# Move the x transpose off TensorE: block-permuted DMA loads plus VectorE 32×32 transposes into an SBUF staging tile, with the semaphores reworked

A Trainium2 kernel in raw Bass, reviewed for correctness before it was run.

## The reference

~~~python
import numpy as np
import jax
import jax.numpy as jnp
def _softmax(x, axis=-1):
    return jax.nn.softmax(x, axis=axis)
def _gelu(x):
    return jax.nn.gelu(x, approximate=True)
def _silu(x):
    return jax.nn.silu(x)
def _sigmoid(x):
    return jax.nn.sigmoid(x)
def _layernorm(x, axis=-1, eps=1e-05):
    m = jnp.mean(x, axis=axis, keepdims=True)
    v = jnp.var(x, axis=axis, keepdims=True)
    return (x - m) / jnp.sqrt(v + eps)
def _scatter_add(tgt, idx, src, axis=0):
    return tgt.at[idx].add(src)
def _segment_sum(src, seg, n):
    return jax.ops.segment_sum(src, seg, n)
kernel_name = 'mk_adj_resnorm_d1_adj_r2_9a4e15'
def setup_inputs(seed: int=0):
    np.random.seed(seed)
    _w = jnp.asarray
    def _rec_inputs():
        import jax
        import jax.numpy as jnp
        _gk = jax.random.key(seed)
        x = 7.22e-05 + 1 * jax.random.normal(jax.random.fold_in(_gk, 1), (128, 128, 512), jnp.float32)
        _a = jax.random.bernoulli(jax.random.fold_in(_gk, 2), 0.03125, (128, 128, 128))
        _a = jnp.logical_or(_a, jnp.eye(128, dtype=bool))
        adj = _a.astype(jnp.int32)
        return (x, adj)
    x, adj = _rec_inputs()
    def _L0_gnn_setup():
        import jax, jax.numpy as jnp
        import numpy as np
        import math
        D_MODEL = 512
        N_HEADS = 16
        D_HEAD = D_MODEL // N_HEADS
        B, S = (4, 1024)
        key = jax.random.key(seed)
        ks = jax.random.split(key, 10)
        x = jax.random.normal(ks[0], (B, S, D_MODEL), dtype=jnp.float32)
        mask = jax.random.randint(ks[1], (B, S, S), 0, 2, dtype=jnp.int32)
        eye = jnp.eye(S, dtype=jnp.int32)[None]
        mask = jnp.maximum(mask, eye)
        std = 1.0 / math.sqrt(D_MODEL)
        Wq = jax.random.normal(ks[2], (D_MODEL, D_MODEL), dtype=jnp.float32) * std
        Wk = jax.random.normal(ks[3], (D_MODEL, D_MODEL), dtype=jnp.float32) * std
        Wv = jax.random.normal(ks[4], (D_MODEL, D_MODEL), dtype=jnp.float32) * std
        Wo = jax.random.normal(ks[5], (D_MODEL, D_MODEL), dtype=jnp.float32) * std
        bq = jnp.zeros((D_MODEL,), dtype=jnp.float32)
        bk = jnp.zeros((D_MODEL,), dtype=jnp.float32)
        bv = jnp.zeros((D_MODEL,), dtype=jnp.float32)
        bo = jnp.zeros((D_MODEL,), dtype=jnp.float32)
        return {'x': x, 'mask': mask, 'Wq': Wq, 'bq': bq, 'Wk': Wk, 'bk': bk, 'Wv': Wv, 'bv': bv, 'Wo': Wo, 'bo': bo}
    _L0_gnn_all = _L0_gnn_setup()
    _L0_gnn_in = {k: v for k, v in _L0_gnn_all.items() if k in ('Wq', 'bq', 'Wk', 'bk', 'Wv', 'bv', 'Wo', 'bo')}
    del _L0_gnn_all
    return {'x': x, 'adj': adj, 'L0_gnn_Wq': _L0_gnn_in['Wq'], 'L0_gnn_bq': _L0_gnn_in['bq'], 'L0_gnn_Wk': _L0_gnn_in['Wk'], 'L0_gnn_bk': _L0_gnn_in['bk'], 'L0_gnn_Wv': _L0_gnn_in['Wv'], 'L0_gnn_bv': _L0_gnn_in['bv'], 'L0_gnn_Wo': _L0_gnn_in['Wo'], 'L0_gnn_bo': _L0_gnn_in['bo']}
def reference(x, adj, L0_gnn_Wq, L0_gnn_bq, L0_gnn_Wk, L0_gnn_bk, L0_gnn_Wv, L0_gnn_bv, L0_gnn_Wo, L0_gnn_bo):
    import jax
    import jax.numpy as jnp
    def _L0_gnn_ref(x, mask, Wq, bq, Wk, bk, Wv, bv, Wo, bo):
        import jax, jax.numpy as jnp
        import numpy as np
        import math
        D_MODEL = 512
        N_HEADS = 16
        D_HEAD = D_MODEL // N_HEADS
        B, S = (4, 1024)
        b, s, _ = x.shape
        scale = 1.0 / math.sqrt(D_HEAD)
        def heads(t):
            return t.reshape(b, s, N_HEADS, D_HEAD).transpose(0, 2, 1, 3)
        q = heads(x @ Wq + bq)
        k = heads(x @ Wk + bk)
        v = heads(x @ Wv + bv)
        scores = jnp.einsum('bhqd,bhkd->bhqk', q, k) * scale
        scores = jnp.where(mask[:, None] == 0, -jnp.inf, scores)
        attn = jax.nn.softmax(scores, axis=-1)
        out = jnp.einsum('bhqk,bhkd->bhqd', attn, v)
        out = out.transpose(0, 2, 1, 3).reshape(b, s, D_MODEL)
        return out @ Wo + bo
    x = _layernorm(x + _L0_gnn_ref(x, adj, L0_gnn_Wq, L0_gnn_bq, L0_gnn_Wk, L0_gnn_bk, L0_gnn_Wv, L0_gnn_bv, L0_gnn_Wo, L0_gnn_bo), axis=-1)
    return x
_drawn_inputs = setup_inputs
def setup_inputs(seed=0):
    import zlib
    import numpy as np
    out = dict(_drawn_inputs(seed))
    spreads = {'L0_gnn_bq': (0.0, 0.1),
     'L0_gnn_bk': (0.0, 0.1),
     'L0_gnn_bv': (0.0, 0.1),
     'L0_gnn_bo': (0.0, 0.1)}
    factors = {}
    for name, (base, spread) in spreads.items():
        noise = np.random.default_rng([zlib.crc32(name.encode()), seed]).standard_normal(out[name].shape)
        drawn = base * np.exp(spread * noise) if base else spread * noise
        out[name] = jnp.asarray(drawn.astype(out[name].dtype))
    for name, factor in factors.items():
        out[name] = (out[name] * factor).astype(out[name].dtype)
    return out
~~~

## The kernel before

This version passed the check below.

~~~python
from contextlib import ExitStack
import concourse.bass as bass
from concourse import mybir
ALU = mybir.AluOpType
ACT = mybir.ActivationFunctionType
F32 = mybir.dt.float32
F32R = mybir.dt.float32r
I32 = mybir.dt.int32
AX_X = mybir.AxisListType.X
P = 128
GB = 4
ROUND = 8
DH = 32
MASKED = -3.0e38
EPS = 1e-5
def gnn_attention(nc, x, adj, Wq, bq, Wk, bk, Wv, bv, Wo, bo, out):
    NB, S, D = x.shape
    KC = D // P
    H = D // DH
    HC = H // KC
    TOK = GB * S
    SCALE = float(DH) ** -0.5
    assert S == P and KC == GB == HC == 4 and NB % ROUND == 0
    FIRST, LAST = -ROUND, NB + 1
    BODY = 3
    ROUNDS = (NB - ROUND - BODY) // ROUND
    TAIL = BODY + ROUND * ROUNDS
    with ExitStack() as ctx:
        def sb(name, shape, dt=F32):
            return ctx.enter_context(nc.sbuf_tensor(name, shape, dt))
        def bank(name, shape):
            return ctx.enter_context(nc.psum_tensor(name, shape, F32))
        def sem(name):
            return ctx.enter_context(nc.semaphore(name))
        w_hi = [sb(f"w{w}_hi", [P, KC, D], F32R) for w in "qkvo"]
        w_lo = [sb(f"w{w}_lo", [P, KC, D], F32R) for w in "qkvo"]
        x_in = [sb(f"x_in{i}", [P, GB, D]) for i in range(2)]
        xT_hi = [sb(f"xT_hi{i}", [P, KC, TOK], F32R) for i in range(2)]
        xT_lo = [sb(f"xT_lo{i}", [P, KC, TOK], F32R) for i in range(2)]
        qT = [sb(f"qT{i}", [P, KC, TOK]) for i in range(2)]
        kT = [sb(f"kT{i}", [P, KC, TOK]) for i in range(2)]
        v = sb("v", [P, ROUND, D])
        probs = [sb(f"probs{i}", [P, H, S]) for i in range(2)]
        probsT = sb("probsT", [P, H, S])
        oT_hi = sb("oT_hi", [P, KC, S], F32R)
        oT_lo = sb("oT_lo", [P, KC, S], F32R)
        rows = sb("rows", [P, 4, D])
        adj_in = [sb(f"adj_in{i}", [P, GB, S], I32) for i in range(2)]
        mask_add = sb("mask_add", [P, 2, S])
        ident = sb("ident", [P, P])
        bq_col = sb("bq_col", [P, KC])
        bq_scaled = sb("bq_scaled", [P, KC])
        bk_col = sb("bk_col", [P, KC])
        bv_all = sb("bv_all", [P, D])
        bo_all = sb("bo_all", [P, D])
        neg_max = sb("neg_max", [P, 2, H])
        exp_sum = sb("exp_sum", [P, 2, H])
        inv_sum = sb("inv_sum", [P, 2, H])
        moments = sb("moments", [P, 2, 6])
        mean_var = sb("mean_var", [P, 2, 2])
        var_eps = sb("var_eps", [P, 2])
        rstd = sb("rstd", [P, 2])
        minus_half = sb("minus_half", [P, 1])
        eps = sb("eps", [P, 1])
        scores = bank("scores", [P, HC, KC * S])
        pT_bank = [bank(f"pT_bank{i}", [P, HC * S]) for i in range(2)]
        bank_a = bank("bank_a", [P, D])
        bank_b = bank("bank_b", [P, D])
        w_loaded = [sem(f"w{w}_loaded") for w in "qkvo"]
        consts_loaded = sem("consts_loaded")
        x_loaded = [sem(f"x_loaded{i}") for i in range(2)]
        adj_loaded = [sem(f"adj_loaded{i}") for i in range(2)]
        rows_loaded = [sem(f"rows_loaded{i}") for i in range(4)]
        rows_stored = [sem(f"rows_stored{i}") for i in range(4)]
        cleared = sem("cleared")
        ident_ready = sem("ident_ready")
        w_hi_ready = sem("w_hi_ready")
        w_lo_ready = sem("w_lo_ready")
        bq_ready = sem("bq_ready")
        xT_done, xT_hi_ready, xT_lo_ready = sem("xT_done"), sem("xT_hi_ready"), sem("xT_lo_ready")
        q_done, q_ready = sem("q_done"), sem("q_ready")
        k_done, k_ready = sem("k_done"), sem("k_ready")
        v_done, v_ready = sem("v_done"), sem("v_ready")
        scores_done, masked, mask_ready = sem("scores_done"), sem("masked"), sem("mask_ready")
        o_done, o_hi_ready, o_lo_ready = sem("o_done"), sem("o_hi_ready"), sem("o_lo_ready")
        y_done, y_added, bo_added = sem("y_done"), sem("y_added"), sem("bo_added")
        moments_ready, mean_ready = sem("moments_ready"), sem("mean_ready")
        var_ready, rstd_ready, normed = sem("var_ready"), sem("rstd_ready"), sem("normed")
        max_ready, exp_ready = sem("max_ready"), sem("exp_ready")
        inv_ready, probs_ready = sem("inv_ready"), sem("probs_ready")
        pT_done, pT_ready = sem("pT_done"), sem("pT_ready")
        class Step:
            def __init__(self, n, u):
                self.n, self.u = n, u
                self.peeled = isinstance(n, int)
            def has(self, ahead):
                return not self.peeled or 0 <= ROUND * self.n + self.u + ahead < NB
            def slot(self, ahead, slots):
                return (self.u + ahead) % slots
            def group(self, ahead):
                return (self.u + ahead) // GB % 2
            def fills(self, ahead, slots):
                return (ROUND // slots) * self.n + (self.u + ahead) // slots + 1
            def batch(self, ahead):
                return ROUND * self.n + (self.u + ahead)
        def wait(eng, semaphore, step, ahead, per=1, more=0):
            if step.peeled:
                upto = per * step.batch(ahead) + (more if per > 1 else 1)
                upto = min(upto, per * NB)
                if upto > 0:
                    eng.wait_ge(semaphore, upto)
            else:
                eng.wait_ge(semaphore, per * ROUND * step.n + (per * (step.u + ahead) + (more if per > 1 else 1)))
        def run(eng, do_step):
            for s in range(FIRST, BODY):
                do_step(Step(s // ROUND, s % ROUND))
            with eng.Fori(0, ROUNDS) as n:
                for u in range(BODY, BODY + ROUND):
                    do_step(Step(n, u))
            for s in range(TAIL, LAST + 1):
                do_step(Step(s // ROUND, s % ROUND))
        block = ctx.enter_context(nc.Block())
        @block.sync
        def _(sp):
            staging = [probs[0], probs[1], probsT, rows]
            sp.dma_start(x_in[0][:], x[0:GB].rearrange("b t d -> t b d")).then_inc(x_loaded[0], 16)
            sp.dma_start(bq_col[:], bq.rearrange("(c p) -> p c", p=P),
                         allow_slow_non_contiguous=True).then_inc(consts_loaded, 16)
            sp.dma_start(bk_col[:], bk.rearrange("(c p) -> p c", p=P),
                         allow_slow_non_contiguous=True).then_inc(consts_loaded, 16)
            sp.dma_start(bv_all[:], bv.partition_broadcast(P)).then_inc(consts_loaded, 16)
            sp.dma_start(bo_all[:], bo.partition_broadcast(P)).then_inc(consts_loaded, 16)
            def load_weight(w, dram):
                flat = staging[w][:].rearrange("p a b -> p (a b)").rearrange("p (c n) -> p c n", c=KC)
                sp.dma_start(flat, dram.rearrange("(c p) n -> p c n", p=P)).then_inc(w_loaded[w], 16)
            load_weight(0, Wq)
            def step(st):
                u = st.u
                if st.has(-3):
                    slot = st.slot(-3, 4)
                    wait(sp, normed, st, -3)
                    sp.dma_start(out[bass.ds(st.batch(-3), 1)].rearrange("b t d -> t (b d)"),
                                 rows[:, slot, :]).then_inc(rows_stored[slot], 16)
                if st.has(0):
                    slot = st.slot(0, 4)
                    if not st.peeled or st.batch(0) >= 4:
                        sp.wait_ge(rows_stored[slot], 16 * (st.fills(0, 4) - 1))
                    else:
                        sp.wait_ge(w_lo_ready, 4)
                    sp.dma_start(rows[:, slot, :],
                                 x[bass.ds(st.batch(0), 1)].rearrange("b t d -> t (b d)")
                                 ).then_inc(rows_loaded[slot], 16)
                if u % GB == 0 and st.has(12):
                    g = st.group(12)
                    wait(sp, xT_done, st, 7)
                    sp.dma_start(x_in[g][:], x[bass.ds(st.batch(12), GB)].rearrange("b t d -> t b d")
                                 ).then_inc(x_loaded[g], 16)
                if st.peeled and st.batch(0) == FIRST:
                    for w, dram in ((1, Wk), (2, Wv), (3, Wo)):
                        load_weight(w, dram)
                if u % GB == 0 and st.has(4):
                    g = st.group(4)
                    wait(sp, mask_ready, st, -1)
                    sp.dma_start(adj_in[g][:], adj[bass.ds(st.batch(4), GB)].rearrange("b q k -> q b k")
                                 ).then_inc(adj_loaded[g], 16)
            run(sp, step)
            for slot in range(4):
                b = NB - 4 + slot
                if b == NB - 1:
                    sp.wait_ge(normed, NB)
                    sp.dma_start(out[b:b + 1].rearrange("b t d -> t (b d)"),
                                 rows[:, slot, :]).then_inc(rows_stored[slot], 16)
            for slot in range(4):
                sp.wait_ge(rows_stored[slot], 16 * (NB // 4))
        @block.gpsimd
        def _(pool):
            nc.gpsimd.memset(ident[:], 0.0).then_inc(cleared, 1)
            nc.gpsimd.memset(minus_half[:], -0.5).then_inc(cleared, 1)
            nc.gpsimd.memset(eps[:], EPS).then_inc(cleared, 1)
            pool.wait_ge(cleared, 3)
            nc.gpsimd.affine_select(out=ident[:], in_=ident[:], compare_op=ALU.not_equal, fill=1.0, base=0,
                                    pattern=[[-1, P]], channel_multiplier=1).then_inc(ident_ready, 1)
            pool.wait_ge(consts_loaded, 64)
            def step(st):
                if st.has(1):
                    if st.u % GB == GB - 1:
                        pool.wait_ge(adj_loaded[st.group(1)], 16 * st.fills(1, ROUND))
                    wait(pool, masked, st, -1)
                if st.has(-1):
                    slot = st.slot(-1, 4)
                    pool.wait_ge(rows_loaded[slot], 16 * st.fills(-1, 4))
                    nc.gpsimd.tensor_tensor(rows[:, slot, :], rows[:, slot, :], bo_all[:],
                                            ALU.add).then_inc(bo_added, 1)
                if st.has(1):
                    nc.gpsimd.tensor_scalar(mask_add[:, st.slot(1, 2), :],
                                            adj_in[st.group(1)][:, st.slot(1, GB), :],
                                            0.0, MASKED, ALU.is_equal, ALU.mult).then_inc(mask_ready, 1)
                if st.has(-2):
                    two = st.slot(-2, 2)
                    wait(pool, mean_ready, st, -2)
                    nc.gpsimd.tensor_tensor(var_eps[:, two:two + 1], mean_var[:, two, 1:2], eps[:],
                                            ALU.add).then_inc(var_ready, 1)
                    wait(pool, var_ready, st, -2)
                    nc.gpsimd.tensor_tensor(rstd[:, two:two + 1], var_eps[:, two:two + 1], minus_half[:],
                                            ALU.pow).then_inc(rstd_ready, 1)
            run(pool, step)
        @block.scalar
        def _(act):
            staging = [probs[0], probs[1], probsT, rows]
            def weight_hi(w):
                act.wait_ge(w_loaded[w], 16)
                nc.scalar.activation(w_hi[w][:].rearrange("p c n -> p (c n)"),
                                     staging[w][:].rearrange("p a b -> p (a b)"),
                                     ACT.Copy).then_inc(w_hi_ready, 1)
                if w == 0:
                    act.wait_ge(bq_ready, 1)
            def exps(st, ahead, c):
                two = st.slot(ahead, 2)
                wait(act, max_ready, st, ahead, per=4, more=c + 1)
                for h in range(HC * c, HC * (c + 1)):
                    last = nc.scalar.activation(probs[two][:, h, :], probs[two][:, h, :], ACT.Exp,
                                                bias=neg_max[:, two, h:h + 1],
                                                accum_out=exp_sum[:, two, h:h + 1])
                last.then_inc(exp_ready, 1)
            def probsT_out(st, c):
                wait(act, pT_done, st, -1, per=4, more=c + 1)
                nc.scalar.activation(probsT[:, HC * c:HC * (c + 1), :].rearrange("p h q -> p (h q)"),
                                     pT_bank[c % 2][:], ACT.Copy).then_inc(pT_ready, 1)
            def step(st):
                chunk = st.u % GB
                if st.has(-2):
                    wait(act, o_done, st, -2)
                    nc.scalar.activation(oT_hi[:].rearrange("p c q -> p (c q)"), bank_a[:],
                                         ACT.Copy).then_inc(o_hi_ready, 1)
                if st.has(-1):
                    if not st.has(3):
                        exps(st, -1, 2)
                    exps(st, -1, 3)
                if st.has(8):
                    wait(act, xT_done, st, 8)
                    nc.scalar.activation(xT_hi[st.group(8)][:, chunk, :], bank_a[:],
                                         ACT.Copy).then_inc(xT_hi_ready, 1)
                if st.peeled and st.batch(0) == -GB - 1:
                    weight_hi(0)
                if st.peeled and st.batch(0) == -GB:
                    weight_hi(1)
                if st.has(4):
                    wait(act, q_done, st, 4)
                    nc.scalar.activation(qT[st.group(4)][:, chunk, :], bank_b[:], ACT.Identity,
                                         bias=bq_scaled[:, chunk:chunk + 1], scale=SCALE).then_inc(q_ready, 1)
                elif st.has(-1):
                    for c in range(KC):
                        probsT_out(st, c)
                if st.peeled and st.batch(0) == -GB:
                    weight_hi(2)
                    weight_hi(3)
                if st.has(0):
                    exps(st, 0, 0)
                if st.has(-1) and st.has(4):
                    probsT_out(st, 0)
                    probsT_out(st, 1)
                if st.has(0):
                    exps(st, 0, 1)
                if st.has(4):
                    wait(act, k_done, st, 4)
                    nc.scalar.activation(kT[st.group(4)][:, chunk, :], bank_a[:], ACT.Identity,
                                         bias=bk_col[:, chunk:chunk + 1]).then_inc(k_ready, 1)
                if st.has(-1) and st.has(4):
                    probsT_out(st, 2)
                    probsT_out(st, 3)
                if st.has(0) and st.has(4):
                    exps(st, 0, 2)
            run(act, step)
        @block.vector
        def _(dve):
            staging = [probs[0], probs[1], probsT, rows]
            dve.wait_ge(consts_loaded, 64)
            nc.vector.tensor_scalar(bq_scaled[:], bq_col[:], SCALE, None, ALU.mult).then_inc(bq_ready, 1)
            def weight_lo(w):
                dve.wait_ge(w_hi_ready, w + 1)
                nc.vector.tensor_tensor(w_lo[w][:].rearrange("p c n -> p (c n)"),
                                        staging[w][:].rearrange("p a b -> p (a b)"),
                                        w_hi[w][:].bitcast(F32).rearrange("p c n -> p (c n)"),
                                        ALU.subtract).then_inc(w_lo_ready, 1)
            def maxima(st, c):
                two = st.slot(0, 2)
                nc.vector.tensor_reduce(neg_max[:, two, HC * c:HC * (c + 1)],
                                        probs[two][:, HC * c:HC * (c + 1), :], axis=AX_X, op=ALU.max,
                                        negate=True).then_inc(max_ready, 1)
            def normalise(st, ahead, c):
                two = st.slot(ahead, 2)
                heads = slice(HC * c, HC * (c + 1))
                wait(dve, exp_ready, st, ahead, per=4, more=c + 1)
                nc.vector.reciprocal(inv_sum[:, two, heads], exp_sum[:, two, heads]).then_inc(inv_ready, 1)
                wait(dve, inv_ready, st, ahead, per=4, more=c + 1)
                nc.vector.tensor_tensor(probs[two][:, heads, :], probs[two][:, heads, :],
                                        inv_sum[:, two, heads].unsqueeze(2).broadcast_to([P, HC, S]),
                                        ALU.mult).then_inc(probs_ready, 1)
            def step(st):
                chunk, two = st.u % GB, st.slot(0, 2)
                slot, half = st.slot(-2, 4), st.slot(-2, 2)
                if st.has(-2):
                    wait(dve, o_hi_ready, st, -2)
                    nc.vector.tensor_tensor(oT_lo[:].rearrange("p c q -> p (c q)"), bank_a[:],
                                            oT_hi[:].bitcast(F32).rearrange("p c q -> p (c q)"),
                                            ALU.subtract).then_inc(o_lo_ready, 1)
                if st.has(-1):
                    normalise(st, -1, 2)
                    normalise(st, -1, 3)
                if st.has(-2):
                    wait(dve, y_done, st, -2)
                    wait(dve, bo_added, st, -2)
                    nc.vector.tensor_tensor(rows[:, slot, :], bank_b[:], rows[:, slot, :],
                                            ALU.add).then_inc(y_added, 1)
                    wait(dve, y_added, st, -2)
                    nc.vector.bn_stats(moments[:, half, :], rows[:, slot, :]).then_inc(moments_ready, 1)
                if st.has(0):
                    wait(dve, scores_done, st, 0)
                    wait(dve, mask_ready, st, 0)
                    if st.has(-2):
                        wait(dve, moments_ready, st, -2)
                    nc.vector.tensor_tensor(
                        probs[two][:].rearrange("p (c j) k -> p j c k", j=HC),
                        scores[:].rearrange("p j (c k) -> p j c k", c=KC),
                        mask_add[:, two, :].unsqueeze(1).unsqueeze(1).broadcast_to([P, HC, KC, S]),
                        ALU.add).then_inc(masked, 1)
                elif st.has(-2):
                    wait(dve, moments_ready, st, -2)
                if st.has(-2):
                    nc.vector.bn_aggr(mean_var[:, half, :], moments[:, half, :]).then_inc(mean_ready, 1)
                if st.has(8):
                    wait(dve, xT_hi_ready, st, 8)
                    nc.vector.tensor_tensor(xT_lo[st.group(8)][:, chunk, :], bank_a[:],
                                            xT_hi[st.group(8)][:, chunk, :].bitcast(F32),
                                            ALU.subtract).then_inc(xT_lo_ready, 1)
                if st.peeled and st.batch(0) == -GB - 1:
                    weight_lo(0)
                if st.peeled and st.batch(0) == -GB:
                    for w in range(1, 4):
                        weight_lo(w)
                if st.has(0):
                    wait(dve, masked, st, 0)
                    for c in range(KC):
                        maxima(st, c)
                if st.has(-2):
                    wait(dve, rstd_ready, st, -2)
                    nc.vector.tensor_scalar(rows[:, slot, :], rows[:, slot, :], mean_var[:, half, 0:1],
                                            rstd[:, half:half + 1], ALU.subtract, ALU.mult).then_inc(normed, 1)
                if st.has(0):
                    normalise(st, 0, 0)
                    normalise(st, 0, 1)
                if st.has(4):
                    wait(dve, v_done, st, 4)
                    nc.vector.tensor_tensor(v[:, st.slot(4, ROUND), :], bank_b[:], bv_all[:],
                                            ALU.add).then_inc(v_ready, 1)
            run(dve, step)
        @block.tensor
        def _(pe):
            pe.wait_ge(ident_ready, 1)
            def three_passes(dst, left, right):
                for c in range(KC):
                    for a, b in ((0, 0), (0, 1), (1, 0)):
                        last = nc.tensor.matmul(dst, left[a](c), right[b](c), start=(c == 0 and a == b),
                                                stop=(c == KC - 1 and a == 1))
                return last
            def scores_of(st, chunks):
                cols = slice(st.u % GB * P, (st.u % GB + 1) * P)
                for c in chunks:
                    for j in range(HC):
                        rows_j = slice(DH * j, DH * (j + 1))
                        last = nc.tensor.matmul(scores[:, j, c * S:(c + 1) * S],
                                                qT[st.group(0)][rows_j, c, cols],
                                                kT[st.group(0)][rows_j, c, cols],
                                                start=True, stop=True, tile_position=(DH * j, 0))
                return last
            def probs_transposed(st, c):
                two = st.slot(-1, 2)
                wait(pe, probs_ready, st, -1, per=4, more=c + 1)
                wait(pe, pT_ready, st, -1, per=4, more=c - 1)
                for j in range(HC):
                    last = nc.tensor.transpose(pT_bank[c % 2][:, j * S:(j + 1) * S],
                                               probs[two][:, HC * c + j, :], ident[:])
                last.then_inc(pT_done, 1)
            def step(st):
                chunk = st.u % GB
                cols = slice(chunk * P, (chunk + 1) * P)
                g = st.group(4)
                if st.has(0):
                    if chunk == 0:
                        wait(pe, q_ready, st, 3)
                        wait(pe, k_ready, st, 3)
                    wait(pe, masked, st, -1)
                    scores_of(st, (0, 1))
                if st.has(-2):
                    if st.peeled and st.batch(-2) == 0:
                        pe.wait_ge(w_lo_ready, 4)
                    wait(pe, o_lo_ready, st, -2)
                    wait(pe, v_ready, st, 3)
                    wait(pe, y_added, st, -3)
                    three_passes(bank_b[:], [lambda c: oT_hi[:, c, :], lambda c: oT_lo[:, c, :]],
                                 [lambda c: w_hi[3][:, c, :], lambda c: w_lo[3][:, c, :]]).then_inc(y_done, 1)
                if st.has(0):
                    scores_of(st, (2, 3)).then_inc(scores_done, 1)
                if st.has(8):
                    if chunk == 0:
                        pe.wait_ge(x_loaded[st.group(8)], 16 * st.fills(8, ROUND))
                    if st.has(-2):
                        wait(pe, o_lo_ready, st, -2)
                    else:
                        wait(pe, k_ready, st, 3)
                        wait(pe, xT_lo_ready, st, 7)
                    for b in range(GB):
                        last = nc.tensor.transpose(bank_a[:, b * S:(b + 1) * S],
                                                   x_in[st.group(8)][:, b, cols], ident[:])
                    last.then_inc(xT_done, 1)
                if st.has(4):
                    if chunk == 0:
                        wait(pe, xT_lo_ready, st, 7)
                    if st.peeled and st.batch(4) == 0:
                        pe.wait_ge(w_lo_ready, 1)
                    wait(pe, y_added, st, -2)
                    wait(pe, v_ready, st, 3)
                    three_passes(bank_b[:], [lambda c: w_hi[0][:, c, cols], lambda c: w_lo[0][:, c, cols]],
                                 [lambda c: xT_hi[g][:, c, :], lambda c: xT_lo[g][:, c, :]]).then_inc(q_done, 1)
                if st.has(-1):
                    probs_transposed(st, 0)
                    probs_transposed(st, 1)
                if st.has(4):
                    wait(pe, xT_lo_ready, st, 8)
                    if st.peeled and st.batch(4) == 0:
                        pe.wait_ge(w_lo_ready, 2)
                    three_passes(bank_a[:], [lambda c: w_hi[1][:, c, cols], lambda c: w_lo[1][:, c, cols]],
                                 [lambda c: xT_hi[g][:, c, :], lambda c: xT_lo[g][:, c, :]]).then_inc(k_done, 1)
                if st.has(-1):
                    probs_transposed(st, 2)
                    probs_transposed(st, 3)
                if st.has(4):
                    wait(pe, q_ready, st, 4)
                    if st.peeled and st.batch(4) == 0:
                        pe.wait_ge(w_lo_ready, 3)
                    three_passes(bank_b[:], [lambda c: xT_hi[g][:, c, cols], lambda c: xT_lo[g][:, c, cols]],
                                 [lambda c: w_hi[2][:, c, :], lambda c: w_lo[2][:, c, :]]).then_inc(v_done, 1)
                if st.has(-1):
                    wait(pe, k_ready, st, 4)
                    wait(pe, v_ready, st, -1)
                    for c in range(KC):
                        wait(pe, pT_ready, st, -1, per=4, more=c + 1)
                        for j in range(HC):
                            h = HC * c + j
                            last = nc.tensor.matmul(bank_a[DH * j:DH * (j + 1), c * S:(c + 1) * S],
                                                    v[:, st.slot(-1, ROUND), DH * h:DH * (h + 1)],
                                                    probsT[:, h, :], start=True, stop=True,
                                                    tile_position=(0, DH * j))
                    last.then_inc(o_done, 1)
            run(pe, step)
_INS = ['x', 'adj', 'L0_gnn_Wq', 'L0_gnn_bq', 'L0_gnn_Wk', 'L0_gnn_bk', 'L0_gnn_Wv', 'L0_gnn_bv',
        'L0_gnn_Wo', 'L0_gnn_bo']
def kernel(**inputs):
    import numpy as _np
    import concourse.bacc as _bacc
    from concourse import mybir as _mybir
    from concourse.bass_utils import run_bass_kernel_spmd as _run
    nc = _bacc.Bacc("TRN2", target_bir_lowering=False, num_devices=1)
    arrays, args = {}, []
    for name in _INS:
        a = _np.ascontiguousarray(inputs[name])
        arrays[f"in_{name}_dram"] = a
        args.append(nc.dram_tensor(f"in_{name}_dram", a.shape, _mybir.dt.from_np(a.dtype), kind="ExternalInput").ap())
    shape = arrays["in_x_dram"].shape
    args.append(nc.dram_tensor("out_dram", shape, _mybir.dt.float32, kind="ExternalOutput").ap())
    gnn_attention(nc, *args)
    r = _run(nc, [arrays], core_ids=[0])
    return r.results[0]["out_dram"]
~~~

## The change

The change takes the four per-step TensorE transposes of `x` away, and with them their use of `bank_a`. The DMA places 32×32 blocks of `x` so that one VectorE block transpose of `x_in[:, chunk, :]` yields a full feature-major chunk in `xT_raw`, which ScalarE and VectorE then split into `xT_hi` and `xT_lo`. `x_in` shrinks to a single buffer refilled chunk by chunk, with one load semaphore per chunk. PE then needs only the attention-output hand-off before it writes the K projection into `bank_a`.

~~~diff
--- before.py
+++ after.py
@@ -33,9 +33,10 @@
         def sem(name):
             return ctx.enter_context(nc.semaphore(name))
         w_hi = [sb(f"w{w}_hi", [P, KC, D], F32R) for w in "qkvo"]
         w_lo = [sb(f"w{w}_lo", [P, KC, D], F32R) for w in "qkvo"]
-        x_in = [sb(f"x_in{i}", [P, GB, D]) for i in range(2)]
+        x_in = sb("x_in", [P, KC, TOK])
+        xT_raw = sb("xT_raw", [P, TOK])
         xT_hi = [sb(f"xT_hi{i}", [P, KC, TOK], F32R) for i in range(2)]
         xT_lo = [sb(f"xT_lo{i}", [P, KC, TOK], F32R) for i in range(2)]
         qT = [sb(f"qT{i}", [P, KC, TOK]) for i in range(2)]
         kT = [sb(f"kT{i}", [P, KC, TOK]) for i in range(2)]
@@ -67,9 +68,9 @@
         bank_a = bank("bank_a", [P, D])
         bank_b = bank("bank_b", [P, D])
         w_loaded = [sem(f"w{w}_loaded") for w in "qkvo"]
         consts_loaded = sem("consts_loaded")
-        x_loaded = [sem(f"x_loaded{i}") for i in range(2)]
+        x_loaded = [sem(f"x_loaded{i}") for i in range(KC)]
         adj_loaded = [sem(f"adj_loaded{i}") for i in range(2)]
         rows_loaded = [sem(f"rows_loaded{i}") for i in range(4)]
         rows_stored = [sem(f"rows_stored{i}") for i in range(4)]
         cleared = sem("cleared")
@@ -122,9 +123,15 @@
         block = ctx.enter_context(nc.Block())
         @block.sync
         def _(sp):
             staging = [probs[0], probs[1], probsT, rows]
-            sp.dma_start(x_in[0][:], x[0:GB].rearrange("b t d -> t b d")).then_inc(x_loaded[0], 16)
+            def load_x(batch, c):
+                blocks = x[bass.ds(batch, GB)].rearrange("b (k t) (c q f) -> c q t (b k) f", t=DH, q=HC, f=DH)
+                for q in range(HC):
+                    sp.dma_start(x_in[DH * q:DH * (q + 1), c, :].rearrange("t (b f) -> t b f", f=DH),
+                                 blocks[c, q]).then_inc(x_loaded[c], 16)
+            for c in range(KC):
+                load_x(0, c)
             sp.dma_start(bq_col[:], bq.rearrange("(c p) -> p c", p=P),
                          allow_slow_non_contiguous=True).then_inc(consts_loaded, 16)
             sp.dma_start(bk_col[:], bk.rearrange("(c p) -> p c", p=P),
                          allow_slow_non_contiguous=True).then_inc(consts_loaded, 16)
@@ -149,13 +156,11 @@
                         sp.wait_ge(w_lo_ready, 4)
                     sp.dma_start(rows[:, slot, :],
                                  x[bass.ds(st.batch(0), 1)].rearrange("b t d -> t (b d)")
                                  ).then_inc(rows_loaded[slot], 16)
-                if u % GB == 0 and st.has(12):
-                    g = st.group(12)
-                    wait(sp, xT_done, st, 7)
-                    sp.dma_start(x_in[g][:], x[bass.ds(st.batch(12), GB)].rearrange("b t d -> t b d")
-                                 ).then_inc(x_loaded[g], 16)
+                if st.has(12 - u % GB):
+                    wait(sp, xT_done, st, 8)
+                    load_x(st.batch(12 - u % GB), u % GB)
                 if st.peeled and st.batch(0) == FIRST:
                     for w, dram in ((1, Wk), (2, Wv), (3, Wo)):
                         load_weight(w, dram)
                 if u % GB == 0 and st.has(4):
@@ -236,10 +241,12 @@
                     if not st.has(3):
                         exps(st, -1, 2)
                     exps(st, -1, 3)
                 if st.has(8):
+                    if chunk == 0:
+                        wait(act, v_done, st, 3)
                     wait(act, xT_done, st, 8)
-                    nc.scalar.activation(xT_hi[st.group(8)][:, chunk, :], bank_a[:],
+                    nc.scalar.activation(xT_hi[st.group(8)][:, chunk, :], xT_raw[:],
                                          ACT.Copy).then_inc(xT_hi_ready, 1)
                 if st.peeled and st.batch(0) == -GB - 1:
                     weight_hi(0)
                 if st.peeled and st.batch(0) == -GB:
@@ -306,8 +313,11 @@
                                             ALU.subtract).then_inc(o_lo_ready, 1)
                 if st.has(-1):
                     normalise(st, -1, 2)
                     normalise(st, -1, 3)
+                if st.has(8):
+                    dve.wait_ge(x_loaded[chunk], 16 * HC * st.fills(8, GB))
+                    nc.vector.transpose(xT_raw[:], x_in[:, chunk, :]).then_inc(xT_done, 1)
                 if st.has(-2):
                     wait(dve, y_done, st, -2)
                     wait(dve, bo_added, st, -2)
                     nc.vector.tensor_tensor(rows[:, slot, :], bank_b[:], rows[:, slot, :],
@@ -329,9 +339,9 @@
                 if st.has(-2):
                     nc.vector.bn_aggr(mean_var[:, half, :], moments[:, half, :]).then_inc(mean_ready, 1)
                 if st.has(8):
                     wait(dve, xT_hi_ready, st, 8)
-                    nc.vector.tensor_tensor(xT_lo[st.group(8)][:, chunk, :], bank_a[:],
+                    nc.vector.tensor_tensor(xT_lo[st.group(8)][:, chunk, :], xT_raw[:],
                                             xT_hi[st.group(8)][:, chunk, :].bitcast(F32),
                                             ALU.subtract).then_inc(xT_lo_ready, 1)
                 if st.peeled and st.batch(0) == -GB - 1:
                     weight_lo(0)
@@ -400,20 +410,8 @@
                     three_passes(bank_b[:], [lambda c: oT_hi[:, c, :], lambda c: oT_lo[:, c, :]],
                                  [lambda c: w_hi[3][:, c, :], lambda c: w_lo[3][:, c, :]]).then_inc(y_done, 1)
                 if st.has(0):
                     scores_of(st, (2, 3)).then_inc(scores_done, 1)
-                if st.has(8):
-                    if chunk == 0:
-                        pe.wait_ge(x_loaded[st.group(8)], 16 * st.fills(8, ROUND))
-                    if st.has(-2):
-                        wait(pe, o_lo_ready, st, -2)
-                    else:
-                        wait(pe, k_ready, st, 3)
-                        wait(pe, xT_lo_ready, st, 7)
-                    for b in range(GB):
-                        last = nc.tensor.transpose(bank_a[:, b * S:(b + 1) * S],
-                                                   x_in[st.group(8)][:, b, cols], ident[:])
-                    last.then_inc(xT_done, 1)
                 if st.has(4):
                     if chunk == 0:
                         wait(pe, xT_lo_ready, st, 7)
                     if st.peeled and st.batch(4) == 0:
@@ -425,9 +423,9 @@
                 if st.has(-1):
                     probs_transposed(st, 0)
                     probs_transposed(st, 1)
                 if st.has(4):
-                    wait(pe, xT_lo_ready, st, 8)
+                    wait(pe, o_lo_ready, st, -2)
                     if st.peeled and st.batch(4) == 0:
                         pe.wait_ge(w_lo_ready, 2)
                     three_passes(bank_a[:], [lambda c: w_hi[1][:, c, cols], lambda c: w_lo[1][:, c, cols]],
                                  [lambda c: xT_hi[g][:, c, :], lambda c: xT_lo[g][:, c, :]]).then_inc(k_done, 1)
~~~

## The check

The check is the build for the chip, then a run in the instruction-level simulator with its race detector on. The run must end, and the outputs must be finite and agree with the reference within bounds. The ways it can end:

A. it passes
B. a data race: two accesses to the same memory (SBUF, PSUM or DRAM) that nothing orders, a PSUM bank conflict among them
C. a semaphore race: a wait that different increments can meet, or an increment or clear that is not ordered with a wait and can change what the wait sees
D. deadlock or hang: instructions wait on each other for ever, whether the build finds the cycle, the simulator stops, or the run times out
E. NaN or inf turns up in an output or on the way
F. wrong values: finite, but they differ from the reference by more than the check allows
G. a read of memory that was never written or still holds another tile's data, or an access out of bounds
H. the build refuses the kernel: no space, an operand or instruction that the hardware rules do not allow, or a check of the builder such as low-precision accumulation
I. the chip stops the program with an error

## The review, before the run

**Layout.** `load_x` puts `x[b, 32k+t, 128c+32q+f]` at partition `32q+t`, column `32(4b+k)+f`. The merge `(b k)` is legal because 4·32·512 equals the batch stride. The Trainium skill's VectorE page says a DVE transpose works on independent 32×32 blocks. The result sits at partition `32q+f`, column `128b+32k+t`, which is the required transpose. The last dim is contiguous (128 B), and `x_in` plus `xT_raw` take 10 KiB per partition where 16 KiB stood.

**x_loaded.** Each fill adds 4·16 = 64. `16 * HC * st.fills(8, GB)` gives 64 at step -8, 128 at step -4 and 64·32 at step 119. Loads are the initial four plus steps -8 to 115, so 32 per chunk. A refill starts only after `wait(sp, xT_done, st, 8)`, so two fills never share the count in flight. The last dynamic slice is 124..127, in bounds.

**x_in.** The refill of chunk c follows the transpose that read it. Safe.

**xT_raw.** Transpose → `xT_done` → ACT → `xT_hi_ready` → DVE subtract is ordered. The next transpose follows ACT's read through `xT_hi_ready`. It follows DVE's own subtract only by queue order during startup. That is a same-engine write after read on an in-order engine, a smaller doubt.

**xT_hi / xT_lo reuse.** `wait(act, v_done, st, 3)` at chunk 0 covers PE's last read of the old group. DVE inherits it through `xT_hi_ready`.

**Deadlock.** ACT's `exps(st, -1, 3)` precedes DVE's `normalise`, then the transpose, then ACT's `xT_hi`. In steady state `o_done` already implies the new `v_done` wait. SP waits for step s's transpose, whose data was requested at step s-4. No cycle found.

**bank_a: the least trusted place.** PE writes it with K and then O. ACT reads K from it into `kT` (`k_ready`); ACT and DVE read O. The new guard before K is `wait(pe, o_lo_ready, st, -2)`. In steady state it suffices: O at step s-1 waited `wait(pe, k_ready, st, 4)`, and `o_lo_ready` follows that O.

Startup differs. O first runs at step 1 (`st.has(-1)`), while K runs from step -4. For steps up to 1 the guard's target is `batch(-2)+1 = s-1 ≤ 0`, so `wait` emits nothing. The deleted block held `wait(pe, k_ready, st, 3)` in its `else` branch. The deleted `wait(pe, xT_lo_ready, st, 8)` also implied that ACT had passed the previous step's K read.

Take step -3:
- PE must not overwrite `bank_a` until ACT has read step -4's K, which is `k_ready >= 1`.
- PE's waits before that K are `v_ready >= 1` from DVE step -4, earlier `q_ready >= 1`, and weight semaphores.
- ACT issues the Q activation, `weight_hi(2)` and `weight_hi(3)` before the K activation, so none of these implies that the K read finished.
- `wait(pe, xT_lo_ready, st, 7)` is chunk 0 only, and step -3 is chunk 1.

Steps -2 and -1 are the same. Step 0 is saved by the chunk-0 `k_ready` wait before the scores.

Step 1 is open again. `v_ready` and `probs_ready` from DVE step 0 depend on `exps(st, 0, 0)` and `exps(st, 0, 1)`, and ACT issues both before step 0's K activation.

So PE's `three_passes(bank_a[:], ...)` and ACT's read of the same bank and partitions have no semaphore path between them in the prologue. The skill's PSUM page requires a guard by bank and quadrant for such a pair. In likely timing ACT reads well before PE arrives, so values would probably be right, but a race detector that follows orderings should report it.

**Numerics.** The hi/lo split is the same arithmetic from an exact copy, so no change is expected. `xT_raw` and `x_in` are fully written before they are read.

Chances: A 13%, B 77%, C 2%, D 2%, E 0.5%, F 2%, G 0.5%, H 2.5%, I 0.5%.

Forecast: B.

## The result

The version failed with a data race.

~~~text
RaceCondition: Single-core race (core 0)
WRITE(xT_raw) without proper synchronization with prior op READ(xT_raw) which is DVE instruction #3, but this WRITE is only synchronized with DVE instructions through #2.
Prior Instruction I-1785 : DVE TensorTensor wait:S[xT_hi_ready]>=1 out=[dt.float32r@xT_lo0_set:[[2048, 128], [1, 512]]] in=[dt.float32@xT_raw_set:[[512, 128], [1, 512]], dt.float32@xT_hi0_set:[[2048, 128], [1, 512]]] op=AluOpType.subtract  update:S[xT_lo_ready]++1
Current Instruction I-1787 : DVE StreamTranspose wait:S[x_loaded1]>=64 out=[dt.float32@xT_raw_set:[[512, 128], [1, 512]]] in=[dt.float32@x_in_set+512:[[2048, 128], [1, 512]]]  update:S[xT_done]++1
~~~

## The repair

A later version passed the same check. Against the failing version:

~~~diff
--- before.py
+++ after.py
@@ -316,6 +316,7 @@
                     normalise(st, -1, 3)
                 if st.has(8):
                     dve.wait_ge(x_loaded[chunk], 16 * HC * st.fills(8, GB))
+                    wait(dve, xT_lo_ready, st, 7)
                     nc.vector.transpose(xT_raw[:], x_in[:, chunk, :]).then_inc(xT_done, 1)
                 if st.has(-2):
                     wait(dve, y_done, st, -2)
@@ -424,7 +425,10 @@
                     probs_transposed(st, 0)
                     probs_transposed(st, 1)
                 if st.has(4):
-                    wait(pe, o_lo_ready, st, -2)
+                    if st.has(-2):
+                        wait(pe, o_lo_ready, st, -2)
+                    else:
+                        wait(pe, k_ready, st, 3)
                     if st.peeled and st.batch(4) == 0:
                         pe.wait_ge(w_lo_ready, 2)
                     three_passes(bank_a[:], [lambda c: w_hi[1][:, c, cols], lambda c: w_lo[1][:, c, cols]],
~~~

## Which parts matter

Each of these was run through the same check:

- only the part of the repair at lines 319 to 319 (from `nc.vector.transpose(xT_raw[:], x_in[:, chunk, :]).then_inc(xT_done, 1)`) of the failing version: failed with a data race ("PsumBankConflict: PSUM bank conflict (core 0): PE WRITE(bank_a) and the earlier Activation READ(bank_a) both use PSUM bank 6, partitions 0-31, and nothing orders them: the earlier instruction is Activation instruction #11 and engine PE is only synchronized with Activation instructions through #10. Two engines may not access one 2048-byte PSUM bank within the same 32-partition quadrant at the same time, reads included and whether or not their bytes overlap (here partitions 0-127 on Activation and 0-127 on PE): the bank is one single-ported RAM per partiti")
- only the part of the repair at lines 427 to 427 (from `wait(pe, o_lo_ready, st, -2)`) of the failing version: failed with a data race, as before

## Why

**The reported fault.** The new staging tile `xT_raw` is written each step by `nc.vector.transpose(xT_raw[:], x_in[:, chunk, :])`. Later in the same step VectorE reads it in the subtract that fills `xT_lo`. The next step's transpose overwrites it after one new wait, `dve.wait_ge(x_loaded[chunk], ...)`, and nothing there says that the subtract has finished.

The message counts out as follows:
- VectorE instruction #1 is the `bq_scaled` multiply.
- At step -8 only `has(8)` holds among VectorE's branches. #2 is the transpose and #3 is the subtract, which waits for `xT_hi_ready` >= 1.
- At step -7 the next VectorE instruction is the transpose of chunk 1, which waits for `x_loaded1` >= 64.

`xT_hi_ready` >= 1 comes from ScalarE, which had waited for `xT_done` >= 1, the increment of #2. VectorE is therefore known to be synchronised "through #2", and the subtract is #3. Queue order on one engine did not count as an ordering.

Steps -6, -5 and -4 have the same gap, and so do steps -2, -1 and 0. From step 1 on, `normalise(st, -1, 2)` waits for `inv_ready`. That increment comes from a reciprocal placed after the previous step's subtract, so the steady loop is covered indirectly.

**A second, independent fault.** The run with only the `xT_raw` repair reached a bank conflict on `bank_a`. ScalarE's instructions count out: #1 to #4 are `xT_hi` at steps -8 to -5, and #5 is `weight_hi(0)`. At step -4 come `xT_hi` (#6), `weight_hi(1)` (#7), the Q activation (#8), `weight_hi(2)` and `weight_hi(3)` (#9, #10), and the K activation (#11), which reads `bank_a`.

At step -3 PE has waited for `v_ready` >= 1. VectorE raises it after `weight_lo(3)`, which needs `w_hi_ready` >= 4, so PE is synchronised through #10. PE's K pass then writes `bank_a`. The guard `wait(pe, o_lo_ready, st, -2)` has target batch(-2)+1 = -4 and emits nothing. The deleted transpose block and the replaced `wait(pe, xT_lo_ready, st, 8)` had carried this ordering.

**The repair.**
- `wait(dve, xT_lo_ready, st, 7)` has target batch(7)+1. At step s that is s+8, exactly the number of subtracts in steps -8 to s-1. At step -7 the target is 1, the increment of #3. This creates the missing ordering.
- The `else` branch with `wait(pe, k_ready, st, 3)` has target s+4 and covers steps below 2. At step -3 it waits for `k_ready` >= 1, the increment of #11. From step 2 on, `o_lo_ready` follows an O pass that had itself waited for `k_ready`, so the old wait is kept there.

Both parts are needed. The first alone failed on `bank_a`; the second alone failed with a data race as before. Each adds a real ordering and neither merely silences the check.

The evidence does not settle whether the values would have been wrong without the detector, since every failing run ended at a race.

## On a chip

For `bank_a` the harm is documented: the Trainium skill's PSUM page says that a TensorE write meeting a ScalarE read in one bank and quadrant raises `PSUM_COLLISION` and can return wrong data, but whether the two overlap in time here is not shown. For `xT_raw`, the skill's VectorE page measures stale data for a same-engine read after write without a semaphore; it measures nothing for this write after read, so harm there is not settled.

## The review in hindsight

The letter was right, and so was the `bank_a` argument. Working out the target of `wait(pe, o_lo_ready, st, -2)` at step -3 and listing ScalarE's order up to `weight_hi(3)` found the exact pair that the run with only the `xT_raw` repair reported.

The check failed earlier, though, at `xT_raw`. The review had the pair in hand and ranked it low: "That is a same-engine write after read on an in-order engine, a smaller doubt." It assumed, without checking, that queue order on VectorE would probably count.

The code pointed the other way. Between #3 and the next transpose VectorE's only wait is `x_loaded`, an increment of SP's DMAs, and for chunk 1 at step -7 those were issued before any step. Tracing what VectorE had been told about its own instructions gives "through #2". Elsewhere the kernel waits on VectorE's own semaphores, as in `wait(dve, y_added, st, -2)` before `bn_stats`, though that is a read after write. Steps -8 and -7 also run before step -3, so this gap was bound to be met first.

## What to carry to other kernels

When a change adds a single-buffered staging tile, find the semaphore that orders its last reader before its next writer, even when both run on one engine; this race detector did not accept queue order for a write after read. When a change deletes an instruction, list the orderings that its waits carried for others, and replace each one. Evaluate every replacement wait with numbers in the prologue, where a target of zero or less emits nothing, and do not let a steady loop that is covered indirectly stand for the first trips.
